# A change to a kernel

A Trainium2 kernel in raw Bass for eight cores. Each change is traced through the code before it is run; then its result is given, and at the end why.

## The inputs

From the reference program:

~~~python
kernel_name = 'mk_prb_d1_jaxref_2048_d0d6b7'
def setup_inputs(seed: int = 0):
    np.random.seed(seed)
    _w = jnp.asarray
    def _L0_attn_setup():
        import jax, jax.numpy as jnp
        import numpy as np
        D_MODEL = 2048
        N_HEADS = 16
        N_KV = 4
        D_HEAD = D_MODEL // N_HEADS
        N_GROUPS = N_HEADS // N_KV
        THETA = 10000.0
        def bitlinear(x, W):
            sw = jnp.mean(jnp.abs(W)) + 1e-05
            Wq = jnp.clip(jnp.round(W / sw), -1.0, 1.0) * sw
            sx = 127.0 / jnp.clip(jnp.max(jnp.abs(x), axis=-1, keepdims=True), 1e-05, None)
            xq = jnp.clip(jnp.round(x * sx), -128.0, 127.0) / sx
            return jnp.einsum('bsd,od->bso', xq, Wq)
        def rope_tables(seq, d_head, dtype=jnp.float32):
            freqs = 1.0 / THETA ** (jnp.arange(0, d_head, 2, dtype=dtype) / d_head)
            t = jnp.arange(seq, dtype=dtype)
            ang = jnp.outer(t, freqs)
            return (jnp.cos(ang), jnp.sin(ang))
        def apply_rope(x, cos, sin):
            c = cos[None, None]
            s = sin[None, None]
            x1, x2 = jnp.split(x, 2, axis=-1)
            return jnp.concatenate([x1 * c - x2 * s, x2 * c + x1 * s], axis=-1)
        key = jax.random.key(seed)
        ks = jax.random.split(key, 5)
        return {'x': jax.random.normal(ks[0], (2, 2048, D_MODEL), jnp.float32), 'Wq': jax.random.normal(ks[1], (D_MODEL, D_MODEL), jnp.float32) * 0.02, 'Wk': jax.random.normal(ks[2], (N_KV * D_HEAD, D_MODEL), jnp.float32) * 0.02, 'Wv': jax.random.normal(ks[3], (N_KV * D_HEAD, D_MODEL), jnp.float32) * 0.02, 'Wo': jax.random.normal(ks[4], (D_MODEL, D_MODEL), jnp.float32) * 0.02}
    _L0_attn_in = _L0_attn_setup()
    def _L0_ffn_setup():
        import jax, jax.numpy as jnp
        import numpy as np
        HIDDEN = 2048
        INTER = 5632
        B, S = (2, 2048)
        def _ternary(key, shape):
            return jax.random.randint(key, shape, -1, 2).astype(jnp.float32)
        key = jax.random.key(seed)
        ks = jax.random.split(key, 7)
        x = jax.random.normal(ks[0], (B, S, HIDDEN), dtype=jnp.float32)
        gate_w = _ternary(ks[1], (INTER, HIDDEN))
        up_w = _ternary(ks[2], (INTER, HIDDEN))
        down_w = _ternary(ks[3], (HIDDEN, INTER))
        gate_s = jax.random.uniform(ks[4], (INTER,), minval=0.01, maxval=0.1, dtype=jnp.float32)
        up_s = jax.random.uniform(ks[5], (INTER,), minval=0.01, maxval=0.1, dtype=jnp.float32)
        down_s = jax.random.uniform(ks[6], (HIDDEN,), minval=0.01, maxval=0.1, dtype=jnp.float32)
        return {'x': x, 'gate_w': gate_w, 'up_w': up_w, 'down_w': down_w, 'gate_s': gate_s, 'up_s': up_s, 'down_s': down_s}
    _L0_ffn_in = _L0_ffn_setup()
    _d = {
        "L0_attn_x": _L0_attn_in["x"],
        "L0_attn_Wq": _L0_attn_in["Wq"],
        "L0_attn_Wk": _L0_attn_in["Wk"],
        "L0_attn_Wv": _L0_attn_in["Wv"],
        "L0_attn_Wo": _L0_attn_in["Wo"],
        "L0_ffn_gate_w": _L0_ffn_in["gate_w"],
        "L0_ffn_up_w": _L0_ffn_in["up_w"],
        "L0_ffn_down_w": _L0_ffn_in["down_w"],
        "L0_ffn_gate_s": _L0_ffn_in["gate_s"],
        "L0_ffn_up_s": _L0_ffn_in["up_s"],
        "L0_ffn_down_s": _L0_ffn_in["down_s"],
    }
    _x0 = _d["L0_attn_x"]
    _d["L0_attn_x"] = jax.random.normal(jax.random.fold_in(jax.random.key(seed), 1), (4, 4096, 2048), dtype=_x0.dtype)
    del _x0
    return _d
~~~

## The kernel

This version passes the check below. Parts that the changes do not touch are left out, as marked.

~~~python
import numpy as np
import ml_dtypes
import concourse.bass as bass
import concourse.mybir as mybir
from concourse.bass import broadcast_tensor_aps
from concourse.bass_utils import run_bass_kernel_spmd
from contextlib import ExitStack
F32 = mybir.dt.float32
BF16 = mybir.dt.bfloat16
AF = mybir.ActivationFunctionType
ALU = mybir.AluOpType
AX = mybir.AxisListType
B, S, D, NH, NKV, DH, IFF = 4, 4096, 2048, 16, 4, 128, 5632
TOWN = 2048
NDT = D // 128
NIT = IFF // 128
HT = TOWN // 2
NB = TOWN // 128
SCALE = float(np.float32(1.0) / np.float32(np.sqrt(np.float32(DH))))
C1 = 12582912.0
EPS = 1e-5
VW = DH + 2
def own_rows(p):
    return np.concatenate([np.arange(128 * (2 * i + p), 128 * (2 * i + p + 1)) for i in range(NB)])
class Chain:
    def __init__(self, eng, sem):
        self.eng, self.sem, self.n = eng, sem, 0
    def step(self, ins):
        ins.then_inc(self.sem, 1)
        self.n += 1
    def settle(self):
        if self.n:
            self.eng.wait_ge(self.sem, self.n)
def build_program():
    nc = bass.Bass("TRN2", target_bir_lowering=False)
    def din(name, shape, dt=F32):
        return nc.dram_tensor(name, shape, dt, kind="ExternalInput").ap()
    def scratch(name, shape, dt):
        return nc.dram_tensor(name, shape, dt, kind="Internal").ap()
# ... lines 40 to 52 left out
    outT = nc.dram_tensor("outT", [NDT, 128, TOWN], F32, kind="ExternalOutput").ap()
# ... lines 54 to 58 left out
    def sem(name):
        return root.enter_context(nc.semaphore(name))
    def sb(name, shape, dt, stack=None, side=None):
        return (stack or root).enter_context(nc.sbuf_tensor(name, shape, dt, side=side))
    def ps(name, shape, dt, stack):
        return stack.enter_context(nc.psum_tensor(name, shape, dt))
# ... lines 65 to 88 left out
    NE = 2 * NIT
    NSTEP = 2 * (NIT + NDT)
# ... lines 91 to 124 left out
    load_no, kind_no, tq_no, seen = {}, {}, {}, {"S": 0, "T": 0, "Q": 0}
# ... lines 126 to 133 left out
    def is_norm(s):
        return 44 <= s < 52
# ... lines 136 to 140 left out
    def phase_ffn():
# ... lines 142 to 153 left out
        with st:
# ... lines 155 to 176 left out
            def dbank(h, tc):
                return (pd if h % 2 == 0 else pu)[tc]
            with nc.Block() as block:
                @block.gpsimd
                def _(e):
                    for n, (half, m, i, j) in enumerate(pieces):
                        if n == 0:
                            e.wait_ge(s_x[1], 16)
                        if n == 2:
                            e.wait_ge(s_x[3], 16)
                        if n >= 8:
                            e.wait_ge(s_grp, piece_end[n - 8])
                        if m == "d":
                            w = 2048 if j < 2 else 1536
                            dst = ring[n % 8][:].rearrange("p a b -> p (a b)")[:, 0:w]
                            src = dn_w[i, :, j * 2048:j * 2048 + w]
                        else:
                            dst = ring[n % 8][:].rearrange("p a b -> p (a b)")
                            src = gu_w[i, "gu".index(m)]
                        e.dma_start(out=dst, in_=src).then_inc(s_w[n % 8], 16)
                    for i in range(2):
                        e.wait_ge(s_bs[i], 16 * 8)
                    for k in range(8):
                        n = len(pieces) + k
                        e.wait_ge(s_grp, piece_end[n - 8])
                        e.dma_start(out=ring[n % 8][:].rearrange("p a b -> p (a b)"), in_=tern[k]
                                    ).then_inc(s_w[n % 8], 16)
# ... lines 204 to 226 left out
                    def bg_store(s):
                        kind, k = task_at[s]
                        q = tq_no[s]
                        e.wait_ge(s_q, q + 1)
                        dst = xq_scr[k] if kind == "T" else tern[k]
                        e.dma_start(out=dst, in_=xqb[q % 2][:]).then_inc(s_bs[q % 2], 16)
                    def xt_load(half, h):
                        n = half * NDT + h
                        if n >= 2:
                            e.wait_ge(s_rs[n % 2], 16 * (n // 2))
                        e.dma_start(out=xTt[n % 2][:], in_=xT_own[h, :, half * HT:(half + 1) * HT]
                                    ).then_inc(s_xT[n % 2], 16)
                    def res_store(half, h):
                        n = half * NDT + h
                        e.wait_ge(s_dev, 2 * n + 2)
                        e.dma_start(out=res_scr[h, :, half * HT:(half + 1) * HT], in_=xTt[n % 2][:]
                                    ).then_inc(s_rs[n % 2], 16)
# ... lines 244 to 273 left out
                def _(t):
                    def transposes(k):
                        t.wait_ge(s_xnb, k + 1)
                        for g in range(2):
                            if k:
                                t.wait_ge((s_ev0, s_ev1)[g], k)
                            for j in range(8):
                                tr = t.transpose(ptr[g][:, j * 128:(j + 1) * 128],
                                                 xnb[k % 2][:, (g * 8 + j) * 128:(g * 8 + j + 1) * 128],
                                                 ident_bf[:])
                            tr.then_inc(s_tr, 1)
# ... lines 285 to 297 left out
                    def have(piece):
                        n = pidx[piece]
                        t.wait_ge(s_w[n % 8], 16 * (n // 8 + 1))
                        return ring[n % 8]
# ... lines 302 to 304 left out
                    for half in range(2):
                        for e, (i, tc) in enumerate(entries[half]):
                            E = half * NE + e
# ... lines 308 to 363 left out
                def _(a):
                    def root_of(m):
                        a.wait_ge(s_var, m + 1)
                        if m >= 2:
                            a.wait_ge((s_nb, s_xn)[m >= 10], m - 1 if m < 10 else m - 9)
                        a.activation(std[:, m % 2:m % 2 + 1], mv[m % 2][:, 1:2], AF.Sqrt, bias=bEPS
                                     ).then_inc(s_std, 1)
                    def norm(k):
                        a.wait_ge(s_nb, k + 1)
                        if k >= 2:
                            a.wait_ge(s_tr, 2 * (k - 1))
                        a.activation(xnb[k % 2][:], x0[:, k * D:(k + 1) * D], AF.Identity,
                                     bias=nb[:, k:k + 1], scale=rstd[:, k:k + 1]).then_inc(s_xnb, 1)
                    def evac(k):
                        a.wait_ge(s_tr, 2 * k + 2)
                        c = k % 8
                        a.activation(xnT[:, 8:16, c * 128:(c + 1) * 128],
                                     ptr[1][:].rearrange("p (a b) -> p a b", b=128),
                                     AF.Identity).then_inc(s_ev1, 1)
                    def silu(half, e):
                        E = half * NE + e
                        a.wait_ge(s_grp, after_e[(half, e, "g")])
                        if E >= 2:
                            a.wait_ge(s_hd, E - 1)
                        i = entries[half][e][0]
                        a.activation(sg[E % 2][:], pg[E % 2][:], AF.Silu,
                                     scale=c_gs[:, i:i + 1]).then_inc(s_sg, 1)
                    def bg(s):
# ... lines 392 to 397 left out
                        if kind == "T":
                            a.wait_ge(s_sx, kind_no[s] + 1)
                            if is_norm(s):
                                kk = s - 36
                                a.wait_ge(s_tr, 2 * (kk - 1))
                                a.activation(xnb[kk % 2][:], xnf[:], AF.Identity).then_inc(s_xnb, 1)
                            a.activation(xnf[:], xnf[:], AF.Identity, bias=bC1,
                                         scale=sx[:, kind_no[s] % 2:kind_no[s] % 2 + 1]
# ... lines 406 to 423 left out
                    for half in range(2):
# ... lines 425 to 436 left out
                        for h in range(NDT):
# ... lines 438 to 441 left out
                            if 106 <= s < 114:
                                T = s - 106
                                tl, g = T // 2, T % 2
                                a.wait_ge(s_xtr, T + 1)
                                a.activation(xA[:, g * 8:(g + 1) * 8, tl * 128:(tl + 1) * 128],
                                             ptr[g][:].rearrange("p (a b) -> p a b", b=128),
                                             AF.Identity).then_inc(s_xev, 1)
                            if s == 117:
                                a.activation(sqf[:], sqf[:], AF.Sqrt, scale=SCALE).then_inc(s_f, 1)
                @block.vector
                def _(v):
                    ch = Chain(v, s_v)
                    def stats(x_of, m):
                        if m >= 2:
                            v.wait_ge(s_std, m - 1)
                        if m:
                            v.wait_ge(s_var, m)
                        for j in range(4):
                            ch.step(v.bn_stats(bst[:, j, :], x_of[:, j * 512:(j + 1) * 512]))
                        ch.settle()
                        v.bn_aggr(mv[m % 2][:], bst[:].rearrange("p a b -> p (a b)")
                                  ).then_inc(s_var, 1)
                    def start_stats(k):
                        v.wait_ge(s_x[k], 16)
                        stats(x0[:, k * D:(k + 1) * D], k)
                    def start_scale(k):
                        v.wait_ge(s_std, k + 1)
                        ch.step(v.reciprocal(rstd[:, k:k + 1], std[:, k % 2:k % 2 + 1]))
                        ch.settle()
                        v.scalar_tensor_tensor(nb[:, k:k + 1], mv[k % 2][:, 0:1], -1.0,
                                               rstd[:, k:k + 1], ALU.mult, ALU.mult
                                               ).then_inc(s_nb, 1)
                    def evac(k):
                        v.wait_ge(s_tr, 2 * k + 1)
                        c = k % 8
                        v.tensor_copy(xnT[:, 0:8, c * 128:(c + 1) * 128],
                                      ptr[0][:].rearrange("p (a b) -> p a b", b=128)
                                      ).then_inc(s_ev0, 1)
                    def gate_up(half, e):
                        E = half * NE + e
                        i, tc = entries[half][e]
                        v.wait_ge(s_sg, E + 1)
                        v.wait_ge(s_grp, after_e[(half, e, "u")])
                        v.scalar_tensor_tensor(hdnT[:, i, tc * 512:(tc + 1) * 512], pu[E % 2][:],
                                               c_us[:, i:i + 1], sg[E % 2][:], ALU.mult, ALU.mult
                                               ).then_inc(s_hd, 1)
                    def down(half, h):
                        n = half * NDT + h
                        v.wait_ge(s_xT[n % 2], 16 * (n // 2 + 1))
                        for tc in range(2):
                            v.wait_ge(s_grp, after_d[(half, h, tc)])
                            sl = slice(tc * 512, (tc + 1) * 512)
                            v.scalar_tensor_tensor(xTt[n % 2][:, sl], dbank(h, tc)[:],
                                                   c_ds[:, h:h + 1], xTt[n % 2][:, sl],
                                                   ALU.mult, ALU.add).then_inc(s_dev, 1)
                    def bg_first(s):
                        if s not in task_at:
# ... lines 499 to 509 left out
                    def bg_second(s):
# ... lines 511 to 517 left out
                        v.tensor_scalar(xnf[:], xw[load_no[s] % 2][:], mv[m % 2][:, 0:1], r,
                                        ALU.subtract, ALU.mult).then_inc(s_xn, 1)
                        v.wait_ge(s_xn, m + 1)
                        ch.step(v.tensor_reduce(mx[:], xnf[:], AX.X, ALU.max,
# ... lines 522 to 543 left out
                    def weight_sums():
                        v.wait_ge(s_red, 40)
                        for c, (lo, hi) in enumerate([(8, 24), (0, 4), (4, 8), (24, 40)]):
                            ch.step(v.tensor_reduce(acc[:, c:c + 1], red[:, lo:hi], AX.X, ALU.add))
                        ch.settle()
                        v.tensor_scalar(acc[:], acc[:], 1.0, None, ALU.mult).then_inc(s_acc, 1)
                    def weight_scales():
                        v.wait_ge(s_pm, 1)
                        ch.step(v.tensor_tensor(swt[:], pd[0][:, 0:4], invn, ALU.mult))
                        ch.settle()
                        ch.step(v.tensor_scalar(swt[:], swt[:], EPS, None, ALU.add))
                        ch.settle()
                        ch.step(v.tensor_tensor(sqf[:], swt[:, 0:1], swt[:, 1:2], ALU.mult))
                        v.reciprocal(winv[:], swt[:]).then_inc(s_sw, 1)
# ... lines 558 to 566 left out
                    for half in range(2):
# ... lines 568 to 589 left out
                        for h in range(NDT):
# ... lines 591 to 598 left out
                            if s == 118:
                                v.wait_ge(s_f, 1)
                                v.tensor_scalar(stokf[:], stok[:], sqf[:], None, ALU.mult)
                                v.tensor_scalar(stokv[:], stok[:], swt[:, 2:3], None, ALU.mult)
                    down(1, NDT - 1)
    phase_ffn()
# ... lines 605 to 607 left out
    qb = [sb(f"qb{i}", [128, NH * 128], BF16, kv_stack, side="right") for i in range(2)]
    tab1 = sb("tab1", [128, 1024], F32, kv_stack, side="right")
    ra = [sb(f"ra{i}", [128, 512], F32, kv_stack, side="right") for i in range(2)]
    rb = [sb(f"rb{i}", [128, 512], F32, kv_stack, side="right") for i in range(2)]
    s_q = [sem("q0"), sem("q1")]
    NP2 = 32 + 24 * 3 + 8
    def loaded(t, n):
        if n < 8:
            t.wait_ge(s_w[n], 16 * (len(pieces) // 8 + 1))
        else:
            t.wait_ge(s_w2[n % 8], 16 * (n // 8))
    def phase_kvq():
# ... lines 620 to 631 left out
        def turn(pos, ng):
            first = max(0, ng - 9)
            at = [first + max(0, k - (ng == 8)) for k in range(8)]
            return [k for k in range(8) if at[k] == pos]
        rope_no = {g: n for n, g in enumerate(g for g in groups if g[0] != "v")}
        v_no = {g: n for n, g in enumerate(g for g in groups if g[0] == "v")}
# ... lines 638 to 643 left out
        with st:
            xqT = [xA[:, :, i * 512:(i + 1) * 512] for i in range(2)]
            xqt = [sb(f"k_xqt{i}", [128, D], BF16, st) for i in range(4)]
            csr = sb("k_csr", [128, 1024], F32, st)
            tab = [sb("k_tab0", [128, 1024], F32, st), tab1]
            qst = sb("k_qst", [128, 4, NH, 128], BF16, st)
            dg = sb("k_dg", [128, 512], F32, st)
# ... lines 651 to 653 left out
            with nc.Block() as block:
                @block.sync
                def _(e):
                    def xq_load(n):
                        if n >= 8:
                            e.wait_ge(s_tr, 2 * (n - 3))
                        e.dma_start(out=xqt[n % 4][:], in_=xq_scr[tiles[n]]).then_inc(s_xq[n % 4], 16)
                    def q_store(c):
                        e.wait_ge(s_ad, rope_no[("q", c, NH - 1)] + 1)
                        e.dma_start(out=q_scr[4 * c:4 * c + 4].rearrange("b p f -> p b f"),
                                    in_=qst[:].rearrange("p b h q -> p b (h q)")
                                    ).then_inc(s_qs, 16)
                    for p, (c, ng) in enumerate(zip(corder, ngs)):
                        for k in range(ng):
                            n = base[c] + k
                            if n >= 8:
                                e.wait_ge(s_mm, pend[n - 8])
                                e.dma_start(out=ring[n % 8][:].rearrange("p a b -> p (a b)"),
                                            in_=tern[k]).then_inc(s_w2[n % 8], 16)
                            if p + 1 < 8:
                                for j, at in enumerate((1, 3, 4, 4)):
                                    if k == ng - 8 + at:
                                        xq_load(4 * (p + 1) + j)
                        if p and corder[p - 1] < 3:
                            q_store(corder[p - 1])
                    for k in range(8):
                        n = NP2 + k
                        e.wait_ge(s_mm, pend[n - 8])
                        e.dma_start(out=ring[n % 8][:].rearrange("p a b -> p (a b)"),
                                    in_=tern[8 + k]).then_inc(s_w2[n % 8], 16)
                    e.wait_ge(s_qs, 48)
                @block.tensor
                def _(t):
                    def transposes(T):
                        tl, g = T // 2, T % 2
                        t.wait_ge(s_xq[tl % 4], 16 * (tl // 4 + 1))
                        t.wait_ge(s_ev, T - 1)
                        for j in range(8):
                            tr = t.transpose(ptr[g][:, j * 128:(j + 1) * 128],
                                             xqt[tl % 4][:, (g * 8 + j) * 128:(g * 8 + j + 1) * 128],
                                             ident_bf[:])
                        tr.then_inc(s_tr, 1)
                    def scale_rows(p):
                        t.wait_ge(s_dg, p + 1)
                        t.matmul(pbc[:], ones, dg[:], start=True, stop=True).then_inc(s_bc, 1)
                    scale_rows(0)
                    for G, g in enumerate(groups):
                        m, c, h = g
                        p = corder.index(c)
                        pos, ng = G - gidx[("k", c, 0)], ngs[p]
                        if pos == 0:
                            t.wait_ge(s_ev, 8 * (p + 1))
                        if G >= 5:
                            old = groups[G - 5]
                            if old[0] == "v":
                                t.wait_ge(s_va, v_no[old] + 1)
                            else:
                                t.wait_ge(s_rp, rope_no[old] + 1)
                        if m == "v":
                            for j in range(4):
                                n = base[c] + 4 + j
                                if h == 0:
                                    loaded(t, n)
                                wt = ring[n % 8][:].rearrange("p a b -> p (a b)")
                                for jj in range(4):
                                    mm = t.matmul(pgr[G % 5][:],
                                                  xqT[p % 2][:, j * 4 + jj, h * 128:(h + 1) * 128],
                                                  wt[:, jj * 512:(jj + 1) * 512],
                                                  start=(j == 0 and jj == 0),
                                                  stop=(j == 3 and jj == 3))
                        else:
                            n = base[c] + (h if m == "k" else 8 + h)
                            loaded(t, n)
                            for dt in range(NDT):
                                mm = t.matmul(pgr[G % 5][:], ring[n % 8][:, dt, :],
                                              xqT[p % 2][:, dt, :], start=(dt == 0),
                                              stop=(dt == NDT - 1))
                        mm.then_inc(s_mm, 1)
                        if p + 1 < 8:
                            if pos == 5:
                                scale_rows(p + 1)
                            for T in turn(pos, ng):
                                transposes(8 * (p + 1) + T)
                @block.scalar
                def _(a):
                    def evac(T):
                        tl, g = T // 2, T % 2
                        a.wait_ge(s_tr, T + 1)
                        a.activation(xqT[tl // 4 % 2][:, g * 8:(g + 1) * 8,
                                                (tl % 4) * 128:(tl % 4 + 1) * 128],
                                     ptr[g][:].rearrange("p (a b) -> p a b", b=128),
                                     AF.Identity).then_inc(s_ev, 1)
                    for G, (m, c, h) in enumerate(groups):
                        p = corder.index(c)
                        pos, ng = G - gidx[("k", c, 0)], ngs[p]
                        if m == "v":
                            tl = 4 * c + h
                            a.wait_ge(s_mm, G + 1)
                            a.activation(vaug[:, tl, :, 0:128],
                                         pgr[G % 5][:].rearrange("p (a b) -> p a b", b=128),
                                         AF.Identity, scale=stokv[:, tl:tl + 1]).then_inc(s_va, 1)
                        if p + 1 < 8:
                            for T in turn(pos, ng):
                                evac(8 * (p + 1) + T)
                        if p == 6 and pos == 0:
                            a.wait_ge(s_qs, 16)
                            for i in range(2):
                                a.dma_start(out=qb[i][:], in_=q_scr[i]).then_inc(s_q[i], 16)
                @block.vector
                def _(v):
                    def diag(p):
                        if p:
                            v.wait_ge(s_bc, p)
                        c = corder[p]
                        for j in range(4):
                            i = v.tensor_scalar(dg[:, j * 128:(j + 1) * 128], ident_f[:],
                                                stokf[:, 4 * c + j:4 * c + j + 1], None, ALU.mult)
                        i.then_inc(s_dg, 1)
                    def tables(p):
                        v.wait_ge(s_cs, 16 * (p + 1))
                        v.wait_ge(s_bc, p + 1)
                        v.tensor_tensor(tab[p % 2][:, 0:512], csr[:, 0:512], pbc[:], ALU.mult)
                        v.tensor_tensor(tab[p % 2][:, 512:1024], csr[:, 512:1024], pbc[:],
                                        ALU.mult).then_inc(s_tab, 1)
                    diag(0)
                    tables(0)
                    for G, g in enumerate(groups):
                        m, c, h = g
                        p = corder.index(c)
                        pos = G - gidx[("k", c, 0)]
                        if m != "v":
                            r = rope_no[g]
                            if pos == 0:
                                v.wait_ge(s_tab, p + 1)
                            v.wait_ge(s_mm, G + 1)
                            if r >= 2:
                                v.wait_ge(s_ad, r - 1)
                            pb, tb = pgr[G % 5], tab[p % 2]
                            v.tensor_tensor(ra[r % 2][:], pb[:], tb[:, 0:512], ALU.mult)
                            v.tensor_tensor(rb[r % 2][0:64, :], pb[64:128, :], tb[64:128, 512:1024],
                                            ALU.mult)
                            v.tensor_tensor(rb[r % 2][64:128, :], pb[0:64, :], tb[0:64, 512:1024],
                                            ALU.mult).then_inc(s_rp, 1)
                        if p + 1 < 8:
                            if pos == 3:
                                diag(p + 1)
                            if pos == 5:
                                tables(p + 1)
                @block.gpsimd
                def _(e):
                    e.memset(vaug[:, :, :, DH:VW], 1.0).then_inc(s_one, 1)
                    e.dma_start(out=csr[:], in_=cs_in[corder[0]]).then_inc(s_cs, 16)
                    for g in groups:
                        m, c, h = g
                        if m == "v":
                            continue
                        r = rope_no[g]
                        e.wait_ge(s_rp, r + 1)
                        p = corder.index(c)
                        if m == "k" and h == 0 and p + 1 < 8:
                            e.wait_ge(s_tab, p + 1)
                            e.dma_start(out=csr[:], in_=cs_in[corder[p + 1]]).then_inc(s_cs, 16)
                        if m == "k":
                            e.tensor_tensor(kT[:, h, c * 512:(c + 1) * 512], ra[r % 2][:],
                                            rb[r % 2][:], ALU.add).then_inc(s_ad, 1)
                        else:
                            if c and h == 0:
                                e.wait_ge(s_qs, 16 * c)
                            e.tensor_tensor(qst[:, :, h, :],
                                            ra[r % 2][:].rearrange("p (b q) -> p b q", q=128),
                                            rb[r % 2][:].rearrange("p (b q) -> p b q", q=128),
                                            ALU.add).then_inc(s_ad, 1)
    phase_kvq()
    units = [(i, kv) for i in range(NB) for kv in range(NKV)]
    unit_no = {u: n for n, u in enumerate(units)}
    pairs = [(i, kv, t) for i, kv in units for t in range(i + 1)]
    NP = len(pairs)
    blk_first = [min(n for n, p in enumerate(pairs) if p[0] == i) for i in range(NB)]
    blk_last = [max(n for n, p in enumerate(pairs) if p[0] == i) for i in range(NB)]
    TR_LAG, OP_LAG = 10, 14
    fill = {n: [] for n in range(NP + 64)}
    tail = []
    share = [12] * 4 + [7] * 8 + [5] * 12 + [4] * 16 + [2] * 14
    for n, k in enumerate(share):
        fill[n] += [("q3", 3, sum(share[:n]) + j) for j in range(k)]
    for i in range(NB):
        at = blk_last[i] + TR_LAG
        if at + 2 < NP + 2:
            fill[at] += [("tr", i, 0)]
            fill[at + 1] += [("tr", i, 1)]
            fill[at + 2] += [("bc", i, 0)]
        else:
            tail += [("tr", i, 0), ("tr", i, 1), ("bc", i, 0)]
    for c in range(3):
        lo = blk_last[4 * c + 3] + OP_LAG
        hi = blk_last[4 * c + 7] + (TR_LAG if c < 2 else 0)
        keep = 0 if c < 2 else 32
        for k in range(256 - keep):
            fill[lo + k * (hi - lo) // (256 - keep)].append(("op", c, k))
        tail = [("op", c, k) for k in range(256 - keep, 256)] + tail
    tail += [("op", 3, k) for k in range(256)]
    bank_of, ord_of, nuse, held, prev = {}, {}, [0, 0], None, 1
    for it in [x for n in range(NP + 2) for x in fill[n]] + tail:
        kind, c, k = it
        use = (kind, c, k // 16) if kind in ("op", "q3") else it
        if use in bank_of:
            if k % 16 == 15:
                held = None
            continue
        bnk = 1 - held if held is not None else 1 - prev
        bank_of[use], ord_of[use] = bnk, nuse[bnk]
        nuse[bnk] += 1
        prev = bnk
        if kind in ("op", "q3"):
            held = bnk
    def phase_attn():
        st = ExitStack()
        s_sc, s_exp, s_msk, s_pv0, s_use = (sem("a_sc"), sem("a_exp"), sem("a_msk"), sem("a_pv0"),
                                            sem("a_use"))
        s_c0, s_c1, s_v, s_cq, s_dg = sem("a_c0"), sem("a_c1"), sem("a_v"), sem("a_cq"), sem("a_dg")
        s_mp = [sem("a_mp0"), sem("a_mp1")]
        s_me = [sem("a_me0"), sem("a_me1")]
        s_qd = [sem("a_qd0"), sem("a_qd1")]
        s_qa = sem("a_qa")
        s_r = [sem(f"a_r{i}") for i in range(2)]
        s_o = [sem(f"a_o{i}") for i in range(4)]
        s_og, s_ov, s_oa = sem("a_og"), sem("a_ov"), sem("a_oa")
        with st:
            qo = [sb(f"a_qo{i}", [128, 512], BF16, st) for i in range(2)]
            pp = [sb(f"a_pp{i}", [128, 1024], BF16, st) for i in range(4)]
            pvs = [sb(f"a_pvs{i}", [128, 4, VW], F32, st) for i in range(2)]
            rs = sb("a_rs", [128, 4], F32, st)
            ctx = [sb(f"a_ctx{i}", [128, D], F32, st) for i in range(2)]
            mx = sb("a_mx", [128, 8], F32, st)
            rsx = sb("a_rsx", [128, 4], F32, st)
            cq = [sb(f"a_cq{i}", [128, D], BF16, st) for i in range(2)]
            cqT = [xA[:, :, i * 512:(i + 1) * 512] for i in range(2)]
            dg = [sb(f"a_dg{i}", [128, 128], F32, st) for i in range(2)]
            bcs = [sb(f"a_bcs{i}", [128, 512], F32, st) for i in range(2)]
            res = [sb(f"a_res{i}", [128, 512], F32, st) for i in range(2)]
            ot = [sb(f"a_ot{i}", [128, 512], F32, st) for i in range(4)]
            psc = [ps(f"a_psc{i}", [128, 1024], F32, st) for i in range(2)]
            pv = [ps(f"a_pv{i}", [128, 512], F32, st) for i in range(2)]
            pm = [ps(f"a_pm{i}", [128, 512], F32, st) for i in range(2)]
            with nc.Block() as block:
                @block.sync
                def _(e):
                    def piece_load(k):
                        e.wait_ge(s_og, k - 7)
                        e.dma_start(out=ring[k % 8][:].rearrange("p a b -> p (a b)"),
                                    in_=tern[8 + k if k < 16 else 24 + k % 16]
                                    ).then_inc(s_w2[k % 8], 16)
                    def q_store(h):
                        e.wait_ge(s_qa, h + 1)
                        e.dma_start(out=q_scr[12:16, :, h * 128:(h + 1) * 128]
                                    .rearrange("b p q -> p b q"),
                                    in_=qo[h % 2][:].rearrange("p (b q) -> p b q", q=128)
                                    ).then_inc(s_qd[h % 2], 16)
                    def res_load(k):
                        if k >= 2:
                            e.wait_ge(s_oa, k - 1)
                        c, h = k // 16, k % 16
                        e.dma_start(out=res[k % 2][:], in_=res_scr[h, :, c * 512:(c + 1) * 512]
                                    ).then_inc(s_r[k % 2], 16)
                    def store(k):
                        c, h = k // 16, k % 16
                        e.wait_ge(s_oa, k + 1)
                        e.dma_start(out=outT[h, :, c * 512:(c + 1) * 512], in_=ot[k % 4][:]
                                    ).then_inc(s_o[k % 4], 16)
                    for k in range(2):
                        res_load(k)
                    for k in range(80):
                        if k + 8 < 80:
                            piece_load(k + 8)
                        if k < 16:
                            q_store(k)
                        else:
                            store(k - 16)
                            if k - 14 < 64:
                                res_load(k - 14)
                    for i in range(4):
                        e.wait_ge(s_o[i], 16 * 16)
                @block.tensor
                def _(t):
                    def beside(it):
                        kind, c, k = it
                        use = (kind, c, k // 16) if kind in ("op", "q3") else it
                        b = bank_of[use]
                        if kind not in ("op", "q3") or k % 16 == 0:
                            if ord_of[use]:
                                t.wait_ge(s_me[b], ord_of[use])
                        if kind == "tr":
                            t.wait_ge(s_cq, c + 1)
                            pt = pm[b][:].bitcast(BF16)
                            for j in range(8):
                                mm = t.transpose(pt[:, j * 128:(j + 1) * 128],
                                                 cq[c % 2][:, (k * 8 + j) * 128:(k * 8 + j + 1) * 128],
                                                 ident_bf[:])
                            mm.then_inc(s_mp[b], 1)
                        elif kind == "bc":
                            t.wait_ge(s_dg, c + 1)
                            t.matmul(pm[b][:, 0:128], ones, dg[c % 2][:], start=True,
                                     stop=True).then_inc(s_mp[b], 1)
                        else:
                            h, dt = k // 16, k % 16
                            n = h if kind == "q3" else 16 + c * 16 + h
                            if dt == 0:
                                loaded(t, NP2 + n)
                                if h == 0 and kind == "op":
                                    for u in [("tr", 4 * c + 3, 0), ("tr", 4 * c + 3, 1)]:
                                        t.wait_ge(s_me[bank_of[u]], ord_of[u] + 1)
                            mm = t.matmul(pm[b][:], ring[n % 8][:, dt, :], cqT[c % 2][:, dt, :],
                                          start=(dt == 0), stop=(dt == NDT - 1))
                            if dt == NDT - 1:
                                mm.then_inc(s_og, 1)
                    def attend(n):
                        i, kv, tt = pairs[n]
# ... lines 971 to 992 left out
                    for n in range(NP + 2):
                        if n < NP:
# ... lines 995 to 1005 left out
                            mm.then_inc(s_sc, 1)
                        for it in fill[n]:
                            beside(it)
                        if n >= 2:
                            attend(n - 2)
                    for it in tail:
                        beside(it)
                @block.scalar
                def _(a):
                    for n, (i, kv, tt) in enumerate(pairs):
                        a.wait_ge(s_sc, n + 1)
                        if n == blk_first[i] and 1 <= i < NB - 1:
                            if i + 1 >= 12:
                                a.wait_ge(s_qd[0], 16 * 8)
                                a.wait_ge(s_qd[1], 16 * 8)
                            a.dma_start(out=qb[(i + 1) % 2][:], in_=q_scr[i + 1]
                                        ).then_inc(s_q[(i + 1) % 2], 16)
                        if n >= 4:
                            a.wait_ge(s_use, n - 3)
                        a.activation(pp[n % 4][:], psc[n % 2][:], AF.Exp).then_inc(s_exp, 1)
                @block.vector
                def _(v):
                    ch = Chain(v, s_v)
                    def evac(it):
                        kind, c, k = it
                        if kind in ("op", "q3") and k % 16 != 15:
                            return
                        use = (kind, c, k // 16) if kind in ("op", "q3") else it
                        b = bank_of[use]
                        if kind == "tr":
                            v.wait_ge(s_mp[b], mp_no[use])
                            v.tensor_copy(cqT[(c // 4) % 2][:, k * 8:(k + 1) * 8,
                                                           (c % 4) * 128:(c % 4 + 1) * 128],
                                          pm[b][:].bitcast(BF16)
                                          .rearrange("p (a b) -> p a b", b=128)).then_inc(s_me[b], 1)
                        elif kind == "bc":
                            v.wait_ge(s_mp[b], mp_no[use])
                            v.tensor_copy(bcs[(c // 4) % 2][:, (c % 4) * 128:(c % 4 + 1) * 128],
                                          pm[b][:, 0:128]).then_inc(s_me[b], 1)
                        elif kind == "q3":
                            h = k // 16
                            v.wait_ge(s_og, h + 1)
                            if h >= 2:
                                v.wait_ge(s_qa, h - 1)
                            v.tensor_tensor(ra[h % 2][:], pm[b][:], tab1[:, 0:512], ALU.mult)
                            v.tensor_tensor(rb[h % 2][0:64, :], pm[b][64:128, :],
                                            tab1[64:128, 512:1024], ALU.mult)
                            v.tensor_tensor(rb[h % 2][64:128, :], pm[b][0:64, :],
                                            tab1[0:64, 512:1024], ALU.mult).then_inc(s_me[b], 1)
                        else:
                            n = c * 16 + k // 16
                            v.wait_ge(s_og, 16 + n + 1)
                            if n >= 4:
                                v.wait_ge(s_o[n % 4], 16 * (n // 4))
                            if k == 15:
                                u = ("bc", 4 * c + 3, 0)
                                v.wait_ge(s_me[bank_of[u]], ord_of[u] + 1)
                            v.tensor_tensor(ot[n % 4][:], pm[b][:], bcs[c % 2][:], ALU.mult
                                            ).then_inc(s_me[b], 1)
                    def unit_out(n):
                        i, kv, tt = pairs[n]
                        u = 4 * i + kv
                        p = pvs[u % 2]
                        v.wait_ge(s_pv0, u + 1)
                        v.tensor_copy(p[:, 0:2, 0:DH + 1],
                                      pv[0][:, 0:2 * VW].rearrange("p (a b) -> p a b", b=VW)
                                      [:, :, 0:DH + 1]).then_inc(s_c0, 1)
# ... lines 1073 to 1082 left out
                        ch.step(v.tensor_tensor(c_.rearrange("p (h d) -> p h d", d=DH), a2, b2,
                                                ALU.mult))
                        ch.settle()
                        m = (i % 2) * 4 + kv
                        ch.step(v.tensor_reduce(mx[:, m:m + 1], c_, AX.X, ALU.max,
                                                apply_absolute_value=True))
                    def quant(i, part):
                        cb = ctx[i % 2]
                        if part == 0:
# ... lines 1092 to 1095 left out
                            ch.step(v.tensor_scalar(rsx[:, 1:2], rsx[:, 0:1], 1e-5, 1.0 / 127.0,
                                                    ALU.max, ALU.mult))
                            ch.settle()
                            ch.step(v.reciprocal(rsx[:, 2:3], rsx[:, 1:2]))
                            ch.step(v.tensor_tensor(rsx[:, 3:4], rsx[:, 1:2], swt[:, 3:4], ALU.mult))
                            ch.settle()
                            ch.step(v.tensor_scalar(cb[:], cb[:], rsx[:, 2:3], C1, ALU.mult, ALU.add))
                        else:
                            ch.settle()
                            if i >= 2:
                                u = ("tr", i - 2, 1)
                                v.wait_ge(s_mp[bank_of[u]], mp_no[u])
                            v.tensor_scalar(cq[i % 2][:], cb[:], C1, None, ALU.subtract
                                            ).then_inc(s_cq, 1)
                            if i >= 2:
                                u = ("bc", i - 2, 0)
                                v.wait_ge(s_mp[bank_of[u]], mp_no[u])
                            v.tensor_scalar(dg[i % 2][:], ident_f[:], rsx[:, 3:4], None, ALU.mult
                                            ).then_inc(s_dg, 1)
                    for n in range(NP + 2 + 4):
                        if n < NP + 2:
                            for it in fill[n]:
                                evac(it)
                            if n >= 2 and pairs[n - 2][2] == pairs[n - 2][0]:
                                unit_out(n - 2)
                        for i in range(NB):
                            if n == blk_last[i] + 3:
                                quant(i, 0)
                            if n == blk_last[i] + 5:
                                quant(i, 1)
                        if n < NP and pairs[n][2] == pairs[n][0]:
                            v.wait_ge(s_exp, n + 1)
                            p4 = pp[n % 4][:].rearrange("p (a h q) -> p a h q", a=2, h=4)
                            a2, b2 = broadcast_tensor_aps(
                                p4, mask[:].rearrange("p a (o q) -> p a o q", o=1))
                            v.tensor_tensor(p4, a2, b2, ALU.mult).then_inc(s_msk, 1)
                    for it in tail:
                        evac(it)
                @block.gpsimd
                def _(e):
                    for h in range(16):
                        use = ("q3", 3, h)
                        b = bank_of[use]
                        e.wait_ge(s_me[b], ord_of[use] + 1)
                        if h >= 2:
                            e.wait_ge(s_qd[h % 2], 16 * (h // 2))
                        e.tensor_tensor(qo[h % 2][:], ra[h % 2][:], rb[h % 2][:], ALU.add
                                        ).then_inc(s_qa, 1)
                    for k in range(64):
                        use = ("op", k // 16, k % 16)
                        b = bank_of[use]
                        e.wait_ge(s_me[b], ord_of[use] + 1)
                        e.wait_ge(s_r[k % 2], 16 * (k // 2 + 1))
                        e.tensor_tensor(ot[k % 4][:], ot[k % 4][:], res[k % 2][:], ALU.add
                                        ).then_inc(s_oa, 1)
    mp_no, cnt = {}, [0, 0]
    for it in [x for n in range(NP + 2) for x in fill[n]] + tail:
        if it[0] not in ("op", "q3"):
            cnt[bank_of[it]] += 1
            mp_no[it] = cnt[bank_of[it]]
    phase_attn()
    kv_stack.close()
    root.close()
    return nc
_NC_CACHE = {}
def _get_nc():
    if "nc" not in _NC_CACHE:
        _NC_CACHE["nc"] = build_program()
    return _NC_CACHE["nc"]
def _tiles(w):
    n, m = w.shape[0] // 128, w.shape[1] // 128
    return np.ascontiguousarray(w.reshape(n, 128, m, 128).transpose(0, 3, 2, 1).reshape(n, 128, m * 128))
def kernel(L0_attn_x, L0_attn_Wq, L0_attn_Wk, L0_attn_Wv, L0_attn_Wo,
           L0_ffn_gate_w, L0_ffn_up_w, L0_ffn_down_w,
# ... lines 1170 to 1193 left out
    for core in range(8):
# ... lines 1195 to 1214 left out
    for core in range(8):
        b, p = core // 2, core % 2
        outf[b, own_rows(p)] = res.results[core]["outT"].reshape(D, TOWN).T
    return outf
~~~

## The check

Each version is built for the chip and then run in the instruction-level simulator with its race detector on. The run must end, and the outputs must be finite and agree with the reference within bounds. A version can fail by a data race, a semaphore race, a deadlock, NaN or inf, wrong values, a read of memory that it has not written, or a refusal by the build. The simulator fills memory that was never written with NaN and refuses most reads of bytes that still belong to an earlier tile.

## Change 1, to the kernel above

~~~diff
--- before.py
+++ after.py
@@ -853,6 +853,7 @@
         tail = [("op", c, k) for k in range(256 - keep, 256)] + tail
     tail += [("op", 3, k) for k in range(256)]
     bank_of, ord_of, nuse, held, prev = {}, {}, [0, 0], None, 1
+    prior, latest = {}, {}
     for it in [x for n in range(NP + 2) for x in fill[n]] + tail:
         kind, c, k = it
         use = (kind, c, k // 16) if kind in ("op", "q3") else it
@@ -862,7 +863,10 @@
             continue
         bnk = 1 - held if held is not None else 1 - prev
         bank_of[use], ord_of[use] = bnk, nuse[bnk]
-        nuse[bnk] += 1
+        if bnk in latest:
+            prior[use] = latest[bnk]
+        latest[bnk] = use
+        nuse[bnk] += kind != "q3"
         prev = bnk
         if kind in ("op", "q3"):
             held = bnk
@@ -874,12 +878,14 @@
         s_mp = [sem("a_mp0"), sem("a_mp1")]
         s_me = [sem("a_me0"), sem("a_me1")]
         s_qd = [sem("a_qd0"), sem("a_qd1")]
-        s_qa = sem("a_qa")
+        s_qa, s_qe, s_qp = sem("a_qa"), sem("a_qe"), sem("a_qp")
         s_r = [sem(f"a_r{i}") for i in range(2)]
         s_o = [sem(f"a_o{i}") for i in range(4)]
         s_og, s_ov, s_oa = sem("a_og"), sem("a_ov"), sem("a_oa")
         with st:
             qo = [sb(f"a_qo{i}", [128, 512], BF16, st) for i in range(2)]
+            qc = [ra[0], ra[1]]
+            qr, qw = rb[0], rb[1]
             pp = [sb(f"a_pp{i}", [128, 1024], BF16, st) for i in range(4)]
             pvs = [sb(f"a_pvs{i}", [128, 4, VW], F32, st) for i in range(2)]
             rs = sb("a_rs", [128, 4], F32, st)
@@ -939,9 +945,12 @@
                         kind, c, k = it
                         use = (kind, c, k // 16) if kind in ("op", "q3") else it
                         b = bank_of[use]
-                        if kind not in ("op", "q3") or k % 16 == 0:
-                            if ord_of[use]:
-                                t.wait_ge(s_me[b], ord_of[use])
+                        if (kind not in ("op", "q3") or k % 16 == 0) and use in prior:
+                            old = prior[use]
+                            if old[0] == "q3":
+                                t.wait_ge(s_qe, old[2] + 1)
+                            else:
+                                t.wait_ge(s_me[b], ord_of[old] + 1)
                         if kind == "tr":
                             t.wait_ge(s_cq, c + 1)
                             pt = pm[b][:].bitcast(BF16)
@@ -1023,6 +1032,14 @@
                         if n >= 4:
                             a.wait_ge(s_use, n - 3)
                         a.activation(pp[n % 4][:], psc[n % 2][:], AF.Exp).then_inc(s_exp, 1)
+                        for kind, c, k in fill[n]:
+                            if kind == "q3" and k % 16 == 15:
+                                h = k // 16
+                                b = bank_of[(kind, c, h)]
+                                a.wait_ge(s_og, h + 1)
+                                if h >= 2:
+                                    a.wait_ge(s_qa, h - 1)
+                                a.activation(qc[h % 2][:], pm[b][:], AF.Identity).then_inc(s_qe, 1)
                 @block.vector
                 def _(v):
                     ch = Chain(v, s_v)
@@ -1043,15 +1060,7 @@
                             v.tensor_copy(bcs[(c // 4) % 2][:, (c % 4) * 128:(c % 4 + 1) * 128],
                                           pm[b][:, 0:128]).then_inc(s_me[b], 1)
                         elif kind == "q3":
-                            h = k // 16
-                            v.wait_ge(s_og, h + 1)
-                            if h >= 2:
-                                v.wait_ge(s_qa, h - 1)
-                            v.tensor_tensor(ra[h % 2][:], pm[b][:], tab1[:, 0:512], ALU.mult)
-                            v.tensor_tensor(rb[h % 2][0:64, :], pm[b][64:128, :],
-                                            tab1[64:128, 512:1024], ALU.mult)
-                            v.tensor_tensor(rb[h % 2][64:128, :], pm[b][0:64, :],
-                                            tab1[0:64, 512:1024], ALU.mult).then_inc(s_me[b], 1)
+                            return
                         else:
                             n = c * 16 + k // 16
                             v.wait_ge(s_og, 16 + n + 1)
@@ -1134,13 +1143,21 @@
                 @block.gpsimd
                 def _(e):
                     for h in range(16):
-                        use = ("q3", 3, h)
-                        b = bank_of[use]
-                        e.wait_ge(s_me[b], ord_of[use] + 1)
+                        e.wait_ge(s_qe, h + 1)
+                        if h:
+                            e.wait_ge(s_qa, h)
+                        e.tensor_tensor(qr[0:64, :], qc[h % 2][64:128, :], tab1[64:128, 512:1024],
+                                        ALU.mult).then_inc(s_qp, 1)
+                        e.wait_ge(s_qp, 3 * h + 1)
+                        e.tensor_tensor(qr[64:128, :], qc[h % 2][0:64, :], tab1[0:64, 512:1024],
+                                        ALU.mult).then_inc(s_qp, 1)
+                        e.wait_ge(s_qp, 3 * h + 2)
+                        e.tensor_tensor(qw[:], qc[h % 2][:], tab1[:, 0:512], ALU.mult
+                                        ).then_inc(s_qp, 1)
+                        e.wait_ge(s_qp, 3 * h + 3)
                         if h >= 2:
                             e.wait_ge(s_qd[h % 2], 16 * (h // 2))
-                        e.tensor_tensor(qo[h % 2][:], ra[h % 2][:], rb[h % 2][:], ALU.add
-                                        ).then_inc(s_qa, 1)
+                        e.tensor_tensor(qo[h % 2][:], qw[:], qr[:], ALU.add).then_inc(s_qa, 1)
                     for k in range(64):
                         use = ("op", k // 16, k % 16)
                         b = bank_of[use]
~~~

### Trace

1. Hunks in order.
   - Planner: `prior`, `latest` added; `nuse[bnk] += kind != "q3"`, so q3 uses no longer count in `ord_of`. Touches banks pm[0], pm[1].
   - Semaphores `s_qe`, `s_qp` added.
   - Aliases: `qc = [ra[0], ra[1]]`, `qr, qw = rb[0], rb[1]`, each [128,512] F32.
   - PE `beside`: the bank wait becomes `s_qe` for a q3 predecessor, `s_me` otherwise.
   - ScalarE: after each Exp, a copy pm[b] to qc[h%2] for q3 heads ending in fill[n].
   - VectorE: q3 evacuation removed, with its waits on `s_og` and `s_qa` and its `s_me` increment.
   - GpSimd: three products and one add per head, chained by `s_qp` and `s_qa`.

2. Counting of `s_me`. VectorE now increments `s_me[b]` only for tr, bc and op, and `ord_of` counts exactly those. The waits `ord_of[u] + 1` in the op path, in `beside` for h == 0 and in GpSimd's second loop all name non-q3 uses, so each still equals the increment number of that use. `mp_no` already excluded op and q3. Nothing prints a remaining wait on `s_me` for a q3 use.

3. Bank hand-over on PE. `prior[use]` is set at the first item of a use, when `latest[bnk]` is the use before it in that bank. For q3 the key is ("q3",3,h), so `old[2] + 1` is h+1, the value after ScalarE's copy of head h. First trip: head 0 has `prev = 1`, so bank 0; head 1 bank 1; head 2 bank 0 waits `s_qe` ≥ 1. A tr at n = 13 falls while a q3 head may hold one bank; it takes the other and waits for the q3 head or tr before it. After it `prev` is the tr's bank, so the next head can reuse the held bank; then PE waits for the immediately preceding head's copy. Each PE write to a bank follows the last reader, whichever engine read it. The ScalarE and VectorE reads of one bank are separated by a PE write that waited for the former and signals the latter.

4. Can ScalarE and PE wait on each other? PE step n issues score n with `s_sc`, then fill[n], then attend(n-2). ScalarE step n does Exp n, then waits `s_og` ≥ h+1 from fill[n]. The q3 items are added to fill first, so no tr of the same n stands before them. At most 12 q3 items per n means at most one head ends per n. If the next head starts in the same fill and bank, it waits `s_qe` ≥ h+1; ScalarE reaches that copy after Exp n, which needs score n (already issued) and `s_use` ≥ n-3, supplied by an earlier attend. PE's waits inside attend and the score code are left out in part, but their printed consumer, Exp n, precedes the copy in ScalarE's order.

5. Does a tr bind the ring? tr 0 sits at n = 3+10 = 13 and waits `s_cq` from VectorE step 3+5 = 8, which depends on PE and ScalarE steps up to about 8. That is strictly earlier, so no ring appears.

6. Sync and GpSimd progress. ScalarE waits `s_qa` ≥ h-1 for h ≥ 2, the add of head h-2. GpSimd head h waits `s_qe` h+1, `s_qa` h, and `s_qd[h%2]` ≥ 16*(h//2), the store of head h-2. Sync iteration k waits `s_og` ≥ k+1 for piece k+8, then `s_qa` ≥ k+1. Head 9 on PE needs piece 9, loaded in sync iteration 1 after store 0. All edges go back to lower heads. Last head: h = 15 waits `s_qd[1]` ≥ 112, seven stores, heads 1 to 13. ScalarE's later wait for 16*8 on both is met after stores 14 and 15, with all q3 finished at n = 53 and the DMA wait at blk_first[11].

7. Scratch reuse on GpSimd. The Trainium skill's GPSIMD page says consecutive Pool instructions are no barrier between Q7 cores. The first product writes qr[0:64] from qc[64:128]; `e.wait_ge(s_qp, 3 * h + 1)` follows, then 3h+2, then 3h+3 before the add. For h = 0 these are 1, 2, 3; for h = 15 they are 46, 47, 48, matching three increments per head. The next head rewrites qr only after `e.wait_ge(s_qa, h)`. qc[h%2] is refilled after `s_qa` ≥ h-1, when add h-2 and, through `s_qp`, its three reads of qc have completed.

8. Operand rules. All GpSimd operands are SBUF: qc, tab1, qr, qw, qo. PSUM is read by ScalarE, which may. Both inputs of each half product start on the same partition, 64 or 0; only the output shifts by 64. Is such a shift allowed on GpSimd? The Trainium skill's GPSIMD page speaks of a Pool instruction reading partitions that a different core wrote, but states no rule on shifted outputs. It also describes `tensor_tensor` cores as working on native partitions, so a build refusal remains a small open risk. Reads and writes are at starts 0 and 64, whole quadrants.

9. Who wrote tab1? `tab[1]` is tab1 and the last chunk has p = 7, odd, so `tables(7)` left it there; the old VectorE code read the same bytes in this phase. qc is written by ScalarE before `s_qe`; qr by two halves and qw whole before the add. No unwritten byte is read.

10. What did the removed VectorE waits also order? VectorE writes xA half 1 at tr 4, and q3 reads that half on PE. blk_last[4] = 59, so tr 4 is at n = 69, after q3's end at 53. Op head 0 ends near n = 59, and VectorE evacuates it after `s_og` ≥ 17, which covers all 16 q3 heads, before the tr 4 evacuation. The order survives without the removed waits. The tr 0 to 3 evacuations write half 0, not q3's half.

11. Values. qw = q*cos part, qr[0:64] = q[64:128]*tab1[64:128,512:1024], qr[64:128] the mirror, sum to BF16: the same F32 products as before, with a plain Identity copy between.

12. No fault follows. The riskiest access is PE's rewriting of a bank read by ScalarE, closed by `t.wait_ge(s_qe, old[2] + 1)`; next is qr's reuse, closed by `e.wait_ge(s_qa, h)`. The residue is the shifted GpSimd output and the left-out attend lines. The forecast is a pass.

Verdict before the run: it passes the check (chance of passing: 83 in 100).

### Result

The version passed the check. It also gave the right result on a Trainium2 chip.

## Why change 1 passed

A near version failed with a data race:

~~~text
RaceCondition: Serialization hazard (Pool instruction with Q7 core 0 reading SBUF partitions 64-79 then Pool instruction with Q7 core 4 reading SBUF partitions 64-79): the earlier instruction is Pool instruction #374 and engine Pool is only synchronized with Pool instructions through #373 when the current instruction issues; two Q7 cores both reading, or both writing, the same 16 SBUF partitions at the same time can corrupt data and hang the Pool engine (seen on trn2 hardware). Make the Pool engine wait for the earlier instruction's completion before it issues the current one.
Earlier instruction:
[cut]
~~~

From that version to this one:

~~~diff
--- before.py
+++ after.py
@@ -1148,10 +1148,12 @@
                             e.wait_ge(s_qa, h)
                         e.tensor_tensor(qr[0:64, :], qc[h % 2][64:128, :], tab1[64:128, 512:1024],
-                                        ALU.mult)
+                                        ALU.mult).then_inc(s_qp, 1)
+                        e.wait_ge(s_qp, 3 * h + 1)
                         e.tensor_tensor(qr[64:128, :], qc[h % 2][0:64, :], tab1[0:64, 512:1024],
                                         ALU.mult).then_inc(s_qp, 1)
+                        e.wait_ge(s_qp, 3 * h + 2)
                         e.tensor_tensor(qw[:], qc[h % 2][:], tab1[:, 0:512], ALU.mult
                                         ).then_inc(s_qp, 1)
-                        e.wait_ge(s_qp, 2 * h + 2)
+                        e.wait_ge(s_qp, 3 * h + 3)
                         if h >= 2:
                             e.wait_ge(s_qd[h % 2], 16 * (h // 2))
~~~

It could most easily have broken inside one head on GpSimd. The first product reads `qc[h % 2][64:128, :]`, so, with the Q7 cores counted from the operand's start, its core 0 reads partitions 64-79. The `qw` product reads `qc[h % 2][:]` from partition 0, so its core 4 reads the same 64-79. In the passing version, the first product increments `s_qp`, and `e.wait_ge(s_qp, 3 * h + 1)` and `e.wait_ge(s_qp, 3 * h + 2)` stand before the `qw` product.

The near version had neither wait, and its first product had no increment. Its message names core 0 reading 64-79 (#374), then core 4 reading 64-79, with Pool synchronized only through #373. The message's tail is cut, but the pair can be read off: among the instructions in the lines that differ, only the first product has inputs that start at 64, and the `qw` product is the next one to read 64-79. The rule comes from the message: two Q7 cores must not both read, or both write, the same 16 partitions at once. It is a hazard of reads, without any data dependency.

The second wait also keeps `qr[64:128, :]` (core 0 writes 64-79) apart from `qw[:]` (core 4 writes 64-79); that variant alone was not run. The next head is held by `e.wait_ge(s_qa, h)`.

The trace in hindsight. The forecast was right. Step 7 decided it: it cited the missing barrier between Q7 cores and quoted the three waits, with 46, 47, 48 at h = 15. It tied them to reuse and dependencies and did not name two cores reading, or writing, the same partitions; step 12 ranked the PSUM bank reuse above it. The pass settles step 8's doubt over the shifted output and the build. Step 4 leaned on the partly left-out `attend` and score code; step 5 on the partly left-out `unit_out` and `quant`, with "up to about 8" unproved; step 9 on the order of chunks in unprinted lines.

To carry over. When elementwise work moves to GpSimd with operands that start at different partitions, count the Q7 cores from each operand's start and check for a completion wait between any two instructions whose different cores both read, or both write, the same 16 partitions, even where no data dependency links them.
